# A change to a kernel

A Trainium2 kernel in raw Bass. Each change is traced through the code before it is run; then its result is given, and at the end why.

## The inputs

From the reference program:

~~~python
kernel_name = 'mk_decoder_postln_d1_seqx_r8_6ca796'
~~~

The reference program's inputs, by name, type and shape:

~~~text
x: float32 [32, 128, 128]
ctx_1024: float32 [32, 128, 128]
mask_BxS2_bf0: bool [32, 128]
L0_attn_wq: float32 [128, 128]
L0_attn_wk: float32 [128, 128]
L0_attn_wv: float32 [128, 128]
L0_attn_wo: float32 [128, 128]
L0_xattn_Wq: float32 [128, 128]
L0_xattn_bq: float32 [128]
L0_xattn_Wk: float32 [128, 128]
L0_xattn_bk: float32 [128]
L0_xattn_Wv: float32 [128, 128]
L0_xattn_bv: float32 [128]
L0_ffn_Wr: float32 [8, 128]
L0_ffn_br: float32 [8]
L0_ffn_W1: float32 [8, 512, 128]
L0_ffn_b1: float32 [8, 512]
L0_ffn_W2: float32 [8, 128, 512]
L0_ffn_b2: float32 [8, 128]
L0_ffn_gamma: float32 [128]
L0_ffn_beta: float32 [128]
~~~

## The kernel

This version passes the check below. Parts that the changes do not touch are left out, as marked.

~~~python
from contextlib import ExitStack
import concourse.bass as bass
from concourse import mybir
def decoder_layer(nc, x, ctx_1024, mask, wq, wk, wv, wo, Wq, bq, Wk, bk, Wv, bv,
                  Wr, br, W1, b1, W2, b2, gamma, beta, out):
    F32, BF16, F16 = mybir.dt.float32, mybir.dt.bfloat16, mybir.dt.float16
    U8, U32, I32 = mybir.dt.uint8, mybir.dt.uint32, mybir.dt.int32
    ALU, ACT, AX = mybir.AluOpType, mybir.ActivationFunctionType, mybir.AxisListType
    B, P, D = x.shape
    H, HD = 16, D // 16
    E, F = W1.shape[0], W1.shape[1]
    FC = F // P
    TB = 4
    T = B // TB
    NT = TB * P
    HS = 32
    HG = D // HS
    X_SCALE = 8.0
    NEG = -1e30
    ROUND = 1.5 * 2.0 ** 23
    A_STEPS, B_STEPS, C_STEPS = 86, 64, 96
    CREDIT = 16
    ctx = ExitStack()
    with ctx:
        def sb(name, shape, dt=F32):
            return ctx.enter_context(nc.sbuf_tensor(name, shape, dt))
        counters = []
        def sem(name):
            s = ctx.enter_context(nc.semaphore(name))
            counters.append(s)
            return s
        def after(eng, s, n):
            eng.wait_ge(s, n + CREDIT)
        def after_dma(eng, s, n):
            eng.wait_ge(s, 16 * (n + CREDIT))
        class Chain:
            def __init__(self, eng, s):
                self.eng, self.s, self.n, self.turn = eng, s, 0, 0
            def __call__(self, instruction):
                instruction.then_inc(self.s, 1)
                self.n += 1
            def settle(self):
                self.eng.wait_ge(self.s, self.n + self.turn)
        X = sb("X", [P, B, D])
        Y = sb("Y", [P, B, D])
# ... lines 46 to 53 left out
        W_T = sb("W_T", [P, 3, D])
        b_qkv = sb("b_qkv", [P, 3, D])
# ... lines 56 to 74 left out
        ident = sb("ident", [P, P])
        ident16 = sb("ident16", [P, P], BF16)
        ones = sb("ones", [P, P])
        sel = sb("sel", [3 * E, E, P], BF16)
        diag = sb("diag", [3 * E, 3, E])
        half = sb("half", [P, B])
        mask8 = sb("mask8", [B, P], U8)
        mask_f = sb("mask_f", [B, P])
        mask_neg = sb("mask_neg", [P, B])
# ... lines 84 to 86 left out
        PS = ctx.enter_context(nc.psum_tensor("PS", [P, 8, 512], F32))
        x_in = ctx.enter_context(nc.semaphore("x_in"))
        w_in = ctx.enter_context(nc.semaphore("w_in"))
        xw_in = ctx.enter_context(nc.semaphore("xw_in"))
        ffn_in = ctx.enter_context(nc.semaphore("ffn_in"))
        out_done = ctx.enter_context(nc.semaphore("out_done"))
        consts = ctx.enter_context(nc.semaphore("consts"))
        prep_pe = ctx.enter_context(nc.semaphore("prep_pe"))
        prep_dve = ctx.enter_context(nc.semaphore("prep_dve"))
        prep_act = ctx.enter_context(nc.semaphore("prep_act"))
        prep_pool = ctx.enter_context(nc.semaphore("prep_pool"))
        w_abs_ready = ctx.enter_context(nc.semaphore("w_abs_ready"))
        w_split = ctx.enter_context(nc.semaphore("w_split"))
        b1_psum = ctx.enter_context(nc.semaphore("b1_psum"))
        dve_chain = ctx.enter_context(nc.semaphore("dve_chain"))
        act_chain = ctx.enter_context(nc.semaphore("act_chain"))
        pool_chain = ctx.enter_context(nc.semaphore("pool_chain"))
# ... lines 104 to 139 left out
        yq_f = sb("yq_f", [P, TB, D])
# ... lines 141 to 149 left out
        shuffle = nc.dram_tensor("shuffle", [B, H, P, HD], F32, kind="Internal").ap()
# ... lines 151 to 174 left out
        cs = sb("cs", [P, TB, D])
        x1T = sb("x1T", [P, TB, P])
        cT = sb("cT", [P, TB, P])
        Qa = sb("Qa", [P, 4, H, HS])
        Ka = sb("Ka", [P, 4, H, HS])
        Va = sb("Va", [P, 8, H, HD + 1])
        QT = sb("QT", [P, 2, HG, P])
        KT = sb("KT", [P, 4, HG, P])
        QmT = sb("QmT", [P, 2, HG, P])
        m2 = sb("m2", [P, 4, H])
        PT = W1_raw[:].rearrange("p (a h) q -> p a h q", a=2)
        sum2 = sb("sum2", [P, H])
        rsum2 = sb("rsum2", [P, H])
        att2 = sb("att2", [P, TB, D])
        z2 = sb("z2", [P, TB, D])
        bn2 = sb("bn2", [P, TB, 6])
        mv2 = sb("mv2", [P, TB, 2])
        ve2 = sb("ve2", [P, TB])
        rstd2 = sb("rstd2", [P, TB])
# ... lines 194 to 197 left out
        x1T_ready = sem("x1T_ready")
        cT_ready = sem("cT_ready")
        proj_psum = sem("proj_psum")
        qkva_ready = sem("qkva_ready")
        qT_psum = sem("qT_psum")
        kT_psum = sem("kT_psum")
        qT_ready = sem("qT_ready")
        kT_ready = sem("kT_ready")
        score_psum = sem("score_psum")
        max_done = sem("max_done")
        m_ready = sem("m_ready")
        qmT_psum = sem("qmT_psum")
        qmT_ready = sem("qmT_ready")
        scoreT_psum = sem("scoreT_psum")
        p_ready = sem("p_ready")
        pv_psum = sem("pv_psum")
        att_ready = sem("att_ready")
        ve2_ready = sem("ve2_ready")
        rstd2_ready = sem("rstd2_ready")
# ... lines 217 to 270 left out
        stored = sem("stored")
        def bc(ap, n):
            return ap.unsqueeze(2).broadcast_to((ap.shape[0], ap.shape[1], n))
        def batch(t, i):
            return bass.ds(TB * t + i, 1)
        def tile(t):
            return bass.ds(TB * t, TB)
        def turns(eng, lag, body, chain=None, steps=0):
            for u in range(lag):
                body(u, u % 2, lambda l, u=u: 0 <= u - l < T)
            with eng.Fori(0, (T - lag) // 2) as pair:
                if chain:
                    first = chain.n
                    chain.turn = pair * steps
                for v in range(2):
                    body(2 * pair + (lag + v), (lag + v) % 2, lambda l: True)
            if chain:
                made = chain.n - first
                assert made == steps, f"the loop makes {made} steps"
                chain.turn = 0
                chain.n += made * ((T - lag) // 2 - 1)
            for u in range(T, T + lag):
                body(u, u % 2, lambda l, u=u: 0 <= u - l < T)
        NC = E * FC
        def prepared(g):
            return (1, g + 2) if g + 2 < E else (0, g + 2 - E)
        block = ctx.enter_context(nc.Block())
        def bcast_dma(eng, dst, src, s):
            eng.dma_start(dst, src.rearrange("(a n) -> a n", a=1).broadcast_to((P, src.shape[0]))).then_inc(s, 16)
        @block.sync
        def _(sp):
# ... lines 302 to 322 left out
            bcast_dma(sp, bet[:], beta, ffn_in)
            def a_turn(u, parity, there):
                for j in range(TB):
                    l, i = divmod(j - 2, TB)
# ... lines 327 to 345 left out
        def _(pool):
# ... lines 347 to 349 left out
            ch(pool.memset(sel[:], 1.0))
            pool.memset(ones[:], 1.0).then_inc(consts, 1)
            pool.memset(half[:], -0.5).then_inc(consts, 1)
            ch.settle()
            for m in (ident, ident16):
                pool.affine_select(out=m[:], in_=m[:], compare_op=ALU.not_equal, fill=1.0, base=0,
                                   pattern=[[-1, P]], channel_multiplier=1).then_inc(consts, 1)
            pool.iota(eiota[:], pattern=[[0, TB], [1, E]], base=0, channel_multiplier=0,
                      allow_small_or_imprecise_dtypes=True).then_inc(consts, 1)
            ch(pool.memset(diag[:], 0.0))
            ch.settle()
# ... lines 361 to 366 left out
            ch(pool.tensor_tensor(diag[:, 0, :], diag[:, 0, :], diag[:, 2, :], ALU.add))
            ch.settle()
            pool.tensor_tensor(sel[:], bc(diag[:, 0, :], P), sel[:], ALU.mult).then_inc(consts, 1)
            ch(pool.memset(Qa[:], 0.0))
            ch(pool.memset(Ka[:], 0.0))
            ch.settle()
            pool.memset(Qa[:, :, :, HD + 1], 1.0).then_inc(consts, 1)
            pool.memset(Ka[:, :, :, HD], 1.0).then_inc(consts, 1)
            pool.memset(Va[:, :, :, HD], 1.0).then_inc(consts, 1)
            pool.memset(xa[:, :, D - 1], 1.0).then_inc(consts, 1)
            pool.wait_ge(prep_dve, 3)
            pool.tensor_tensor(rms1[:], ssq1[:], half[:], ALU.pow).then_inc(prep_pool, 1)
            pool.wait_ge(w_abs_ready, 1)
            pool.partition_all_reduce(w_top_abs[:], w_top_abs[:], P, bass.bass_isa.ReduceOp.max).then_inc(prep_pool, 1)
            def a_turn(u, parity, there):
                for j in range(TB):
                    k = TB * u + j
# ... lines 384 to 401 left out
                    if j == 3 and there(1):
                        after(pool, ms2_ready, u)
                        pool.tensor_tensor(rms2[:], ms2[:], half[:, 0:TB], ALU.pow).then_inc(rms2_ready, 1)
                    if j == 2 and there(2):
                        after(pool, ve1_ready, u - 1)
                        pool.tensor_tensor(rstd1[:], ve1[:], half[:, 0:TB], ALU.pow).then_inc(rstd1_ready, 1)
            turns(pool, 2, a_turn)
            def b_turn(u, parity, there):
                if there(0):
                    after(pool, x1_ready, u + 1)
                    after(pool, x1T_psum, u)
                    pool.tensor_copy(x1s[:], X[:, tile(u), :]).then_inc(x1s_ready, 1)
                if there(2):
                    after(pool, ve2_ready, u - 1)
                    pool.tensor_tensor(rstd2[:], ve2[:], half[:, 0:TB], ALU.pow).then_inc(rstd2_ready, 1)
            turns(pool, 2, b_turn)
            def c_turn(u, parity, there):
                for n in range(NC):
                    if n % FC == 2:
                        split_tile, e = prepared(n // FC)
                        if there(split_tile):
                            i = E * (u - split_tile) + e
                            after(pool, xe_ready, i + 1)
                            after(pool, h_psum, FC * (i - 3))
                            pool.tensor_tensor(spare_pool[:], half[:, 0:1], half[:, 0:1], ALU.mult)
                            pch(pool.tensor_scalar(x_hi[:, e % 4, :], xe[:, e % 2, :], 1.0, None, ALU.mult))
                            pch.settle()
                            pool.tensor_tensor(x_lo[:, e % 4, :], xe[:, e % 2, :], x_hi[:, e % 4, :],
                                               ALU.subtract).then_inc(xsplit_ready, 1)
                    if n == 7 and there(2):
                        after(pool, ve3_ready, u - 1)
                        pool.tensor_tensor(rstd3[:], ve3[:], half[:, 0:TB], ALU.pow).then_inc(rstd3_ready, 1)
                    if n == 15 and there(2):
                        after(pool, ve4_ready, u - 1)
                        pool.tensor_tensor(rstd4[:], ve4[:], half[:, 0:TB], ALU.pow).then_inc(rstd4_ready, 1)
            pch = ch
            turns(pool, 2, c_turn, ch, 2 * E)
        @block.tensor
        def _(pe):
            pe.wait_ge(consts, 10)
            pe.wait_ge(prep_dve, 1)
            pe.matmul(PS[:, 0, 0:4], ones[:], w_abs[:], start=True, stop=True).then_inc(prep_pe, 1)
            pe.transpose(PS[:, 1, 0:B], mask_f[:], ident[0:B, 0:B]).then_inc(prep_pe, 1)
            pe.wait_ge(prep_dve, 4)
            for n in range(4):
# ... lines 447 to 452 left out
            pe.wait_ge(ffn_in, 16 * 10)
            pe.transpose(PS[:, 7, 0:E * FC], b1_rows[:], ident[0:E * FC, 0:E * FC]).then_inc(b1_psum, 1)
            pe.wait_ge(prep_dve, 7)
            for g in range(E * FC // 4):
# ... lines 457 to 461 left out
                last.then_inc(prep_pe, 1)
            pe.transpose(PS[:, 6, 0:E], Wr_raw[:], ident[0:E, 0:E]).then_inc(prep_pe, 1)
            pe.wait_ge(prep_act, 12)
            pe.wait_ge(w_split, E)
            def a_turn(u, parity, there):
                if there(0):
                    after(pe, xq_ready, u + 1)
# ... lines 469 to 473 left out
                def project(j):
                    if there(0):
                        after(pe, qkv_ready, TB * u + j - 1)
                        pe.matmul(PS[:, 1 + j % 2, 0:3 * D], xqT[:, j, :],
                                  w_intT[:, 0:3, :].rearrange("p a d -> p (a d)"),
                                  start=True, stop=True).then_inc(qkv_psum, 1)
                project(0)
                project(1)
# ... lines 482 to 498 left out
            def b_turn(u, parity, there):
                if there(0):
                    after(pe, x1s_ready, u + 1)
                    after(pe, qmT_ready, TB * u - 3)
                    for i in range(TB):
                        last = pe.transpose(PS[:, 4, i * P:(i + 1) * P], x1s[:, i, :], ident[:])
                    last.then_inc(x1T_psum, 1)
                    after_dma(pe, ctx_in, u + 1)
                    after(pe, kT_ready, TB * u - 1)
                    for i in range(TB):
                        last = pe.transpose(PS[:, 5, i * P:(i + 1) * P], cs[:, i, :], ident[:])
                    last.then_inc(cT_psum, 1)
                for j in range(TB):
                    k = TB * u + j
                    l, i = divmod(j - 2, TB)
                    if there(-l):
                        after(pe, qT_ready, k - 1)
                        after(pe, kT_ready, k - 1)
                        for a in range(2):
                            after(pe, p_ready, 2 * (k - 5) + a + 1)
                            after(pe, max_done, 2 * (k - 3) + a + 1)
                            for g in range(HG):
                                for h in (2 * a, 2 * a + 1):
                                    rows = slice(HS * h, HS * h + HS)
                                    last = pe.matmul(PS[:, h, g * P:(g + 1) * P], QT[rows, i % 2, g, :],
                                                     KT[rows, i, g, :], start=True, stop=True)
                            last.then_inc(score_psum, 1)
                    if there(0):
                        if j == 0:
                            after(pe, x1T_ready, u + 1)
                            after(pe, cT_ready, u + 1)
                        after(pe, qkva_ready, k)
                        pe.matmul(PS[:, 6, 0:D], x1T[:, j, :], W_T[:, 0, :], start=True, stop=True)
                        pe.matmul(PS[:, 6, D:3 * D], cT[:, j, :], W_T[:, 1:3, :].rearrange("p a d -> p (a d)"),
                                  start=True, stop=True).then_inc(proj_psum, 1)
                    l, i = divmod(j - 1, TB)
                    if there(-l):
                        after(pe, qkva_ready, k)
                        after(pe, qmT_ready, k - 3)
                        after(pe, kT_ready, k - 1)
                        for g in range(HG):
                            last = pe.transpose(PS[:, 4, g * P:(g + 1) * P],
                                                Qa[:, i, g * HG:(g + 1) * HG, :].rearrange("p h r -> p (h r)"), ident[:])
                        last.then_inc(qT_psum, 1)
                        for g in range(HG):
                            last = pe.transpose(PS[:, 5, g * P:(g + 1) * P],
                                                Ka[:, i, g * HG:(g + 1) * HG, :].rearrange("p h r -> p (h r)"), ident[:])
                        last.then_inc(kT_psum, 1)
                    l, i = divmod(j - 3, TB)
                    if there(-l):
                        after(pe, m_ready, k - 2)
                        after(pe, qT_ready, k if there(-((j - 1) // TB)) else B)
                        after(pe, qmT_ready, k - 3)
                        for g in range(HG):
                            last = pe.transpose(PS[:, 4, g * P:(g + 1) * P],
                                                Qa[:, i, g * HG:(g + 1) * HG, :].rearrange("p h r -> p (h r)"), ident[:])
                        last.then_inc(qmT_psum, 1)
                    l, i = divmod(j - 4, TB)
                    if there(-l):
                        after(pe, qmT_ready, k - 3)
                        for a in range(2):
                            after(pe, max_done, 2 * (k - 2) + a + 1 if there(-((j - 2) // TB)) else 2 * B)
                            after(pe, p_ready, 2 * (k - 5) + a + 1)
                            for g in range(HG):
                                for h in (2 * a, 2 * a + 1):
                                    rows = slice(HS * h, HS * h + HS)
                                    last = pe.matmul(PS[:, h, g * P:(g + 1) * P], KT[rows, i, g, :],
                                                     QmT[rows, i % 2, g, :], start=True, stop=True)
                            last.then_inc(scoreT_psum, 1)
                    l, i = divmod(j - 5, TB)
                    if there(-l):
                        after(pe, p_ready, 2 * (k - 4))
                        after(pe, att_ready, k - 5)
                        for h in range(H):
                            last = pe.matmul(PS[:, 7, h * (HD + 1):(h + 1) * (HD + 1)], PT[:, i % 2, h, :],
                                             Va[:, (TB * parity + j - 5) % 8, h, :], start=True, stop=True)
                        last.then_inc(pv_psum, 1)
            turns(pe, 2, b_turn)
            after(pe, att_ready, B)
            def c_turn(u, parity, there):
                def down(n, lag):
                    i = NC * (u - lag) + n
                    after(pe, h_lo_ready, i + 1)
                    o = PS[:, 4 + (parity - lag) % 2, :]
                    pe.matmul(o, W2_hi[:, n, :], h_hi[:, n % 4, :], start=False, stop=False)
                    pe.matmul(o, W2_hi[:, n, :], h_lo[:, n % 4, :], start=False, stop=False)
                    pe.matmul(o, W2_lo[:, n, :], h_hi[:, n % 4, :], start=False,
                              stop=(n == NC - 1)).then_inc(down_done, 1)
                for n in range(NC):
# ... lines 588 to 592 left out
                    if there(1):
# ... lines 594 to 600 left out
                        pe.matmul(PS[:, n % 4, :], W1_lo[:, n, :], x_hi[:, e % 4, :], start=False,
                                  stop=True).then_inc(h_psum, 1)
                    if n < 2:
                        if there(2):
# ... lines 605 to 643 left out
        def _(act):
# ... lines 645 to 656 left out
            act.wait_ge(prep_pe, 13)
            act.copy(Wr_T[:], PS[:, 6, 0:E]).then_inc(prep_act, 1)
            act.wait_ge(prep_dve, 6)
            def a_turn(u, parity, there):
                if there(0):
                    after(act, xqT_psum, u + 1)
                    after(act, qkv_psum, TB * u)
                    act.copy(xqT[:].rearrange("p a d -> p (a d)"), PS[:, 0, 0:256].bitcast(BF16)).then_inc(xqT_ready, 1)
                for j in range(TB):
                    if there(0):
                        k = TB * u + j
                        after(act, qkv_psum, k + 1)
                        after(act, av_prod, k - 1)
                        act.copy(qkv[:, j % 2, :], PS[:, 1 + j % 2, 0:3 * D]).then_inc(qkv_ready, 1)
                    l, i = divmod(j - 1, TB)
                    l = -l
                    if there(l):
# ... lines 674 to 676 left out
                        act.activation(E1[:, i % 2, :], S1d[:, i % 2, :], ACT.Exp,
                                       scale=c_qk[:, batch(u - l, i)]).then_inc(e1_ready, 1)
                    if j == 3 and there(1):
                        after_dma(act, y_in, TB * u)
                        after(act, ms2_ready, u - 1)
                        act.activation(ysq[:], Y[:, tile(u - 1), :], ACT.Square).then_inc(ysq_ready, 1)
                    if j == 1 and there(2):
                        after(act, yqT_psum, u - 1)
                        after(act, wo_psum, u - 2)
                        act.copy(yqT[:].rearrange("p a d -> p (a d)"), PS[:, 3, 0:256].bitcast(BF16)).then_inc(yqT_ready, 1)
            turns(act, 2, a_turn)
            def b_turn(u, parity, there):
                if there(0):
                    after(act, x1T_psum, u + 1)
                    after(act, proj_psum, TB * u)
                    act.copy(x1T[:].rearrange("p a d -> p (a d)"), PS[:, 4, :]).then_inc(x1T_ready, 1)
                    after(act, cT_psum, u + 1)
                    act.copy(cT[:].rearrange("p a d -> p (a d)"), PS[:, 5, :]).then_inc(cT_ready, 1)
                for j in range(TB):
                    k = TB * u + j
                    l, i = divmod(j - 1, TB)
                    if there(-l):
                        after(act, qT_psum, k)
                        after(act, score_psum, 2 * (k - 2))
                        act.copy(QT[:, i % 2, :, :].rearrange("p a d -> p (a d)"), PS[:, 4, :]).then_inc(qT_ready, 1)
                        after(act, kT_psum, k)
                        after(act, scoreT_psum, 2 * (k - 4))
                        act.copy(KT[:, i, :, :].rearrange("p a d -> p (a d)"), PS[:, 5, :]).then_inc(kT_ready, 1)
                    l, i = divmod(j - 3, TB)
                    if there(-l):
                        after(act, qmT_psum, k - 2)
                        act.copy(QmT[:, i % 2, :, :].rearrange("p a d -> p (a d)"), PS[:, 4, :]).then_inc(qmT_ready, 1)
                    l, i = divmod(j - 4, TB)
                    if there(-l):
                        after(act, pv_psum, k - 5)
                        for a in range(2):
                            after(act, scoreT_psum, 2 * (k - 4) + a + 1)
                            act.activation(PT[:, i % 2].rearrange("p (g h) q -> p h g q", g=HG)[:, 2 * a:2 * a + 2],
                                           PS[:, 2 * a:2 * a + 2, :].rearrange("p h (g q) -> p h g q", g=HG),
                                           ACT.Exp, scale=HD ** -0.5).then_inc(p_ready, 1)
            turns(act, 2, b_turn)
            def c_turn(u, parity, there):
                for n in range(NC):
                    if there(1):
                        i = NC * (u - 1) + n
                        after(act, h_psum, i + 1)
                        after(act, down_done, i - 3)
                        act.activation(h_hi[:, n % 4, :], PS[:, n % 4, :], ACT.Relu).then_inc(h_hi_ready, 1)
                    if n == 2 and there(2):
                        after(act, down_done, NC * (u - 1))
                        after(act, y3_psum, u - 2)
                        act.activation(oT, PS[:, 4 + parity, :], ACT.Copy, scale=o_scale[:]).then_inc(oT_ready, 1)
                    if n == 9 and there(0):
                        after(act, xaT_psum, u + 1)
                        after(act, xe_ready, E * (u - 1))
                        act.activation(xaT[:, parity, :], PS[:, 7, :], ACT.Copy, scale=X_SCALE).then_inc(xaT_ready, 1)
                    if n == 17 and there(0):
                        after(act, gap_ready, u + 1)
                        act.activation(eg[:], gap[:], ACT.Exp, scale=1 / X_SCALE).then_inc(eg_ready, 1)
                    if n == 23 and there(0):
                        after(act, rwT_psum, u + 1)
                        act.copy(rwT[:, parity, :], PS[0:3 * E, 7, 0:256].bitcast(BF16)).then_inc(rwT_ready, 1)
            turns(act, 2, c_turn)
        @block.vector
        def _(dve):
            ch = Chain(dve, dve_chain)
            step, settle = ch, ch.settle
            def settle_apart():
                settle()
                dve.memset(spare[:], 0.0)
            dve.wait_ge(w_in, 16 * 5)
            step(dve.tensor_copy(mask_f[:], mask8[:]))
            settle()
            dve.tensor_reduce(w_abs[:], w_raw[:], AX.X, ALU.add, apply_absolute_value=True).then_inc(prep_dve, 1)
            dve.wait_ge(x_in, 64)
            dve.tensor_reduce(amax1[:], X[:], AX.X, ALU.max, apply_absolute_value=True).then_inc(prep_dve, 1)
            dve.wait_ge(prep_act, 1)
            step(dve.tensor_reduce(ssq1[:], sq_all[:], AX.X, ALU.add))
            settle()
            dve.tensor_scalar(ssq1[:], ssq1[:], 1.0 / D, 1e-6, ALU.mult, ALU.add).then_inc(prep_dve, 1)
            dve.wait_ge(prep_pe, 2)
            step(dve.tensor_scalar(w_mean[:], PS[:, 0, 0:4], 1.0 / (D * D), 1e-5, ALU.mult, ALU.max))
# ... lines 759 to 829 left out
            def norm_stats(z, bn, mv, ve, ready):
                for i in range(TB):
                    step(dve.bn_stats(bn[:, i, :], z[:, i, :]))
                settle_apart()
                for i in range(TB):
                    step(dve.bn_aggr(mv[:, i, :], bn[:, i, :]))
                settle()
                dve.tensor_scalar(ve[:], mv[:, :, 1], 1e-5, None, ALU.add).then_inc(ready, 1)
            def norm_apply(o, z, mv, rstd):
                for i in range(TB):
                    last = dve.tensor_scalar(o(i), z[:, i, :], mv[:, i, 0:1], rstd[:, i:i + 1], ALU.subtract, ALU.mult)
                    if i < TB - 1:
                        step(last)
                return last
            def a_turn(u, parity, there):
# ... lines 845 to 851 left out
                for j in range(TB):
# ... lines 853 to 882 left out
                    if j == 3 and there(1):
# ... lines 884 to 887 left out
                        settle()
                        dve.tensor_scalar(ms2[:], ssq2[:], 1.0 / D, 1e-6, ALU.mult, ALU.add).then_inc(ms2_ready, 1)
                    if j == 0 and there(2):
                        after(dve, rms2_ready, u - 1)
# ... lines 892 to 903 left out
                        settle()
                        dve.tensor_scalar(yq[:], yq_g[:], ROUND, -ROUND, ALU.add, ALU.add).then_inc(yq_ready, 1)
                    if j == 2 and there(2):
                        after(dve, wo_psum, u - 1)
# ... lines 908 to 913 left out
                    if j == 3 and there(2):
                        after(dve, rstd1_ready, u - 1)
                        norm_apply(lambda i: X[:, batch(u - 2, i), :], z1, mv1, rstd1).then_inc(x1_ready, 1)
            turns(dve, 2, a_turn, ch, A_STEPS)
            def b_turn(u, parity, there):
                for j in range(TB):
                    k = TB * u + j
                    l, i = divmod(j - 2, TB)
                    if there(-l):
                        for a in range(2):
                            after(dve, score_psum, 2 * (k - 2) + a + 1)
                            dve.tensor_reduce(m2[:, i, :].rearrange("p (g h) -> p h g", g=HG)[:, 2 * a:2 * a + 2],
                                              PS[:, 2 * a:2 * a + 2, :].rearrange("p h (g t) -> p h g t", g=HG),
                                              AX.X, ALU.max).then_inc(max_done, 1)
                        after(dve, max_done, 2 * (k - 1))
                        dve.tensor_scalar(Qa[:, i, :, HD], m2[:, i, :], -1.0, -0.1 * NEG, ALU.mult,
                                          ALU.min).then_inc(m_ready, 1)
                    if there(0):
                        after(dve, proj_psum, k + 1)
                        after(dve, qmT_psum, k - 3)
                        after(dve, pv_psum, k - 7)
                        p = PS[:, 6, 0:3 * D].rearrange("p (a h d) -> p a h d", a=3, h=H)
                        bb = b_qkv[:].rearrange("p a (h d) -> p a h d", h=H)
                        step(dve.tensor_tensor(Qa[:, j, :, 0:HD], p[:, 0], bb[:, 0], ALU.add))
                        step(dve.tensor_tensor(Va[:, TB * parity + j, :, 0:HD], p[:, 2], bb[:, 2], ALU.add))
                        step(dve.tensor_scalar(Ka[:, j, :, HD + 1], ones[:, 0:H], mask_neg[:, batch(u, j)], None, ALU.mult))
                        dve.tensor_tensor(Ka[:, j, :, 0:HD], p[:, 1], bb[:, 1], ALU.add).then_inc(qkva_ready, 1)
                    l, i = divmod(j - 6, TB)
                    if there(-l):
                        after(dve, pv_psum, k - 5)
                        o = PS[:, 7, 0:H * (HD + 1)].rearrange("p (h d) -> p h d", h=H)
                        step(dve.tensor_scalar(sum2[:], o[:, :, HD], 1e-30, None, ALU.max))
                        settle()
                        step(dve.reciprocal(rsum2[:], sum2[:]))
                        settle()
                        dve.tensor_tensor(att2[:, i, :].rearrange("p (h d) -> p h d", h=H), o[:, :, 0:HD],
                                          bc(rsum2[:], HD), ALU.mult).then_inc(att_ready, 1)
                    if j == 1 and there(2):
                        after(dve, att_ready, TB * (u - 1))
                        step(dve.tensor_tensor(z2[:], att2[:], X[:, tile(u - 2), :], ALU.add))
                        settle()
                        norm_stats(z2, bn2, mv2, ve2, ve2_ready)
                    if j == 3 and there(2):
                        after(dve, rstd2_ready, u - 1)
                        norm_apply(lambda i: X[:, batch(u - 2, i), :], z2, mv2, rstd2).then_inc(x2_ready, 1)
            turns(dve, 2, b_turn, ch, B_STEPS)
            after(dve, x2_ready, T)
            gb = gam[:].unsqueeze(1).broadcast_to((P, TB, D))
            be = bet[:].unsqueeze(1).broadcast_to((P, TB, D))
            def c_turn(u, parity, there):
                for n in range(NC):
                    if there(1):
                        after(dve, h_hi_ready, NC * (u - 1) + n + 1)
                        dve.scalar_tensor_tensor(h_lo[:, n % 4, :], PS[:, n % 4, :], 0.0, h_hi[:, n % 4, :],
                                                 ALU.max, ALU.subtract).then_inc(h_lo_ready, 1)
                    if n % FC == 1:
                        lag, e = prepared(n // FC)
# ... lines 971 to 1044 left out
_INS = ["x", "ctx_1024", "mask_BxS2_bf0", "L0_attn_wq", "L0_attn_wk", "L0_attn_wv", "L0_attn_wo",
        "L0_xattn_Wq", "L0_xattn_bq", "L0_xattn_Wk", "L0_xattn_bk", "L0_xattn_Wv", "L0_xattn_bv",
        "L0_ffn_Wr", "L0_ffn_br", "L0_ffn_W1", "L0_ffn_b1", "L0_ffn_W2", "L0_ffn_b2", "L0_ffn_gamma", "L0_ffn_beta"]
def kernel(**inputs):
# ... lines 1049 to 1054 left out
    for name in _INS:
        a = _np.ascontiguousarray(inputs[name])
        arrays[f"in_{name}_dram"] = a
        args.append(nc.dram_tensor(f"in_{name}_dram", a.shape, _mybir.dt.from_np(a.dtype), kind="ExternalInput").ap())
    args.append(nc.dram_tensor("out_dram", inputs["x"].shape, _mybir.dt.float32, kind="ExternalOutput").ap())
# ... lines 1060 to 1063 left out
~~~

## The check

Each version is built for the chip and then run in the instruction-level simulator with its race detector on. The run must end, and the outputs must be finite and agree with the reference within bounds. A version can fail by a data race, a semaphore race, a deadlock, NaN or inf, wrong values, a read of memory that it has not written, or a refusal by the build. The simulator fills memory that was never written with NaN and refuses most reads of bytes that still belong to an earlier tile.

## Change 1, to the kernel above

~~~diff
--- before.py
+++ after.py
@@ -13,12 +13,13 @@
     TB = 4
     T = B // TB
     NT = TB * P
-    HS = 32
-    HG = D // HS
+    HS = 64
+    HR = P // HS
+    HG = H // HR
     X_SCALE = 8.0
     NEG = -1e30
     ROUND = 1.5 * 2.0 ** 23
-    A_STEPS, B_STEPS, C_STEPS = 86, 64, 96
+    A_STEPS, B_STEPS, C_STEPS = 86, 80, 96
     CREDIT = 16
     ctx = ExitStack()
     with ctx:
@@ -175,18 +176,21 @@
         cs = sb("cs", [P, TB, D])
         x1T = sb("x1T", [P, TB, P])
         cT = sb("cT", [P, TB, P])
-        Qa = sb("Qa", [P, 4, H, HS])
-        Ka = sb("Ka", [P, 4, H, HS])
+        qk_f = sb("qk_f", [P, 2, 2, D])
+        qk_rest = sb("qk_rest", [P, 2, D])
+        QK = sb("QK", [P, 4, 2, H, HS], BF16)
         Va = sb("Va", [P, 8, H, HD + 1])
-        QT = sb("QT", [P, 2, HG, P])
-        KT = sb("KT", [P, 4, HG, P])
-        QmT = sb("QmT", [P, 2, HG, P])
-        m2 = sb("m2", [P, 4, H])
+        QT = sb("QT", [P, 2, HG, P], BF16)
+        KT = sb("KT", [P, 4, HG, P], BF16)
+        QmT = sb("QmT", [P, 2, HG, P], BF16)
+        m2 = sb("m2", [P, H])
+        m_neg = sb("m_neg", [P, H])
+        m_rest = sb("m_rest", [P, 1, H])
         PT = W1_raw[:].rearrange("p (a h) q -> p a h q", a=2)
         sum2 = sb("sum2", [P, H])
         rsum2 = sb("rsum2", [P, H])
         att2 = sb("att2", [P, TB, D])
-        z2 = sb("z2", [P, TB, D])
+        z2 = yq_f
         bn2 = sb("bn2", [P, TB, 6])
         mv2 = sb("mv2", [P, TB, 2])
         ve2 = sb("ve2", [P, TB])
@@ -198,7 +202,9 @@
         x1T_ready = sem("x1T_ready")
         cT_ready = sem("cT_ready")
         proj_psum = sem("proj_psum")
-        qkva_ready = sem("qkva_ready")
+        qkv_copied = sem("qkv_copied")
+        high_ready = sem("high_ready")
+        split_ready = sem("split_ready")
         qT_psum = sem("qT_psum")
         kT_psum = sem("kT_psum")
         qT_ready = sem("qT_ready")
@@ -291,6 +297,15 @@
                 chain.n += made * ((T - lag) // 2 - 1)
             for u in range(T, T + lag):
                 body(u, u % 2, lambda l, u=u: 0 <= u - l < T)
+        def slots(j, side, first, end, by=1):
+            return QK[:, j, side, :, 0:6 * HD].rearrange("p h (s d) -> p h s d", d=HD)[:, :, first:end:by, :]
+        def heads(ap):
+            return ap.rearrange("p (h d) -> p h d", h=H)
+        def banks(a):
+            return PS[:, 2 * a:2 * a + 2, :]
+        def half_heads(ap, a):
+            pat = "p (g r) q -> p r g q" if len(ap.shape) == 3 else "p (g r) -> p r g"
+            return ap[:, 8 * a:8 * a + 8].rearrange(pat, r=HR)
         NC = E * FC
         def prepared(g):
             return (1, g + 2) if g + 2 < E else (0, g + 2 - E)
@@ -367,11 +382,10 @@
             ch(pool.tensor_tensor(diag[:, 0, :], diag[:, 0, :], diag[:, 2, :], ALU.add))
             ch.settle()
             pool.tensor_tensor(sel[:], bc(diag[:, 0, :], P), sel[:], ALU.mult).then_inc(consts, 1)
-            ch(pool.memset(Qa[:], 0.0))
-            ch(pool.memset(Ka[:], 0.0))
+            ch(pool.memset(QK[:], 0.0))
             ch.settle()
-            pool.memset(Qa[:, :, :, HD + 1], 1.0).then_inc(consts, 1)
-            pool.memset(Ka[:, :, :, HD], 1.0).then_inc(consts, 1)
+            pool.memset(QK[:, :, 0, :, 6 * HD + 3], 1.0).then_inc(consts, 1)
+            pool.memset(QK[:, :, 1, :, 6 * HD:6 * HD + 3], 1.0).then_inc(consts, 1)
             pool.memset(Va[:, :, :, HD], 1.0).then_inc(consts, 1)
             pool.memset(xa[:, :, D - 1], 1.0).then_inc(consts, 1)
             pool.wait_ge(prep_dve, 3)
@@ -411,10 +425,32 @@
                     after(pool, x1_ready, u + 1)
                     after(pool, x1T_psum, u)
                     pool.tensor_copy(x1s[:], X[:, tile(u), :]).then_inc(x1s_ready, 1)
-                if there(2):
-                    after(pool, ve2_ready, u - 1)
-                    pool.tensor_tensor(rstd2[:], ve2[:], half[:, 0:TB], ALU.pow).then_inc(rstd2_ready, 1)
-            turns(pool, 2, b_turn)
+                for j in range(TB):
+                    k = TB * u + j
+                    if there(0):
+                        after(pool, split_ready, k)
+                        after(pool, high_ready, k + 1)
+                        for side in range(2):
+                            ch(pool.tensor_tensor(heads(qk_rest[:, side]), heads(qk_f[:, j % 2, side]),
+                                                  slots(j, side, 4, 5)[:, :, 0, :], ALU.subtract))
+                        ch.settle()
+                        pool.tensor_tensor(QK[:, j, 1, :, 6 * HD + 3], ones[:, 0:H],
+                                           mask_neg[:, batch(u, j)].broadcast_to((P, H)), ALU.mult)
+                        for side, (first, end, by) in enumerate(((1, 4, 2), (0, 2, 1))):
+                            for s in range(first, end, by):
+                                ch(pool.tensor_scalar(slots(j, side, s, s + 1)[:, :, 0, :],
+                                                      heads(qk_rest[:, side]), 1.0, None, ALU.mult))
+                        ch.settle()
+                        for side, low in enumerate((5, 2)):
+                            last = pool.tensor_tensor(slots(j, side, low, low + 1)[:, :, 0, :], heads(qk_rest[:, side]),
+                                                      slots(j, side, 1, 2)[:, :, 0, :], ALU.subtract)
+                            if side == 0:
+                                ch(last)
+                        last.then_inc(split_ready, 1)
+                    if j == 2 and there(2):
+                        after(pool, ve2_ready, u - 1)
+                        pool.tensor_tensor(rstd2[:], ve2[:], half[:, 0:TB], ALU.pow).then_inc(rstd2_ready, 1)
+            turns(pool, 2, b_turn, ch, 2 * TB * 7)
             def c_turn(u, parity, there):
                 for n in range(NC):
                     if n % FC == 2:
@@ -499,7 +535,7 @@
             def b_turn(u, parity, there):
                 if there(0):
                     after(pe, x1s_ready, u + 1)
-                    after(pe, qmT_ready, TB * u - 3)
+                    after(pe, qT_ready, TB * u - 1)
                     for i in range(TB):
                         last = pe.transpose(PS[:, 4, i * P:(i + 1) * P], x1s[:, i, :], ident[:])
                     last.then_inc(x1T_psum, 1)
@@ -508,6 +544,19 @@
                     for i in range(TB):
                         last = pe.transpose(PS[:, 5, i * P:(i + 1) * P], cs[:, i, :], ident[:])
                     last.then_inc(cT_psum, 1)
+                def spread(bank, j, side, ready):
+                    for g in range(HG):
+                        last = pe.transpose(PS[:, bank, g * 64:(g + 1) * 64].bitcast(BF16),
+                                            QK[:, j, side, HR * g:HR * g + HR, :].rearrange("p h r -> p (h r)"),
+                                            ident16[:])
+                    last.then_inc(ready, 1)
+                def half_scores(a, left, right, ready):
+                    for g in range(HG // 2):
+                        for r in range(HR):
+                            rows = slice(HS * r, HS * r + HS)
+                            last = pe.matmul(PS[:, 2 * a + r, g * P:(g + 1) * P], left[rows, HG // 2 * a + g, :],
+                                             right[rows, HG // 2 * a + g, :], start=True, stop=True)
+                    last.then_inc(ready, 1)
                 for j in range(TB):
                     k = TB * u + j
                     l, i = divmod(j - 2, TB)
@@ -517,62 +566,50 @@
                         for a in range(2):
                             after(pe, p_ready, 2 * (k - 5) + a + 1)
                             after(pe, max_done, 2 * (k - 3) + a + 1)
-                            for g in range(HG):
-                                for h in (2 * a, 2 * a + 1):
-                                    rows = slice(HS * h, HS * h + HS)
-                                    last = pe.matmul(PS[:, h, g * P:(g + 1) * P], QT[rows, i % 2, g, :],
-                                                     KT[rows, i, g, :], start=True, stop=True)
-                            last.then_inc(score_psum, 1)
+                            half_scores(a, QT[:, i % 2], KT[:, i], score_psum)
                     if there(0):
                         if j == 0:
                             after(pe, x1T_ready, u + 1)
                             after(pe, cT_ready, u + 1)
-                        after(pe, qkva_ready, k)
+                        after(pe, qkv_copied, k)
                         pe.matmul(PS[:, 6, 0:D], x1T[:, j, :], W_T[:, 0, :], start=True, stop=True)
                         pe.matmul(PS[:, 6, D:3 * D], cT[:, j, :], W_T[:, 1:3, :].rearrange("p a d -> p (a d)"),
                                   start=True, stop=True).then_inc(proj_psum, 1)
-                    l, i = divmod(j - 1, TB)
-                    if there(-l):
-                        after(pe, qkva_ready, k)
-                        after(pe, qmT_ready, k - 3)
-                        after(pe, kT_ready, k - 1)
-                        for g in range(HG):
-                            last = pe.transpose(PS[:, 4, g * P:(g + 1) * P],
-                                                Qa[:, i, g * HG:(g + 1) * HG, :].rearrange("p h r -> p (h r)"), ident[:])
-                        last.then_inc(qT_psum, 1)
-                        for g in range(HG):
-                            last = pe.transpose(PS[:, 5, g * P:(g + 1) * P],
-                                                Ka[:, i, g * HG:(g + 1) * HG, :].rearrange("p h r -> p (h r)"), ident[:])
-                        last.then_inc(kT_psum, 1)
                     l, i = divmod(j - 3, TB)
                     if there(-l):
                         after(pe, m_ready, k - 2)
-                        after(pe, qT_ready, k if there(-((j - 1) // TB)) else B)
-                        after(pe, qmT_ready, k - 3)
-                        for g in range(HG):
-                            last = pe.transpose(PS[:, 4, g * P:(g + 1) * P],
-                                                Qa[:, i, g * HG:(g + 1) * HG, :].rearrange("p h r -> p (h r)"), ident[:])
-                        last.then_inc(qmT_psum, 1)
-                    l, i = divmod(j - 4, TB)
+                        after(pe, qT_ready, k - 1 if there(-((j - 2) // TB)) else B)
+                        spread(4, i, 0, qmT_psum)
+                    l, i = divmod(j - 1, TB)
                     if there(-l):
-                        after(pe, qmT_ready, k - 3)
-                        for a in range(2):
+                        after(pe, split_ready, k)
+                        after(pe, kT_ready, k - 1)
+                        spread(5, i, 1, kT_psum)
+                    def half_outputs(a):
+                        l, i = divmod(j - 5, TB)
+                        if there(-l):
+                            after(pe, p_ready, 2 * (k - 5) + a + 1)
+                            after(pe, att_ready, k - 5)
+                            for h in range(8 * a, 8 * a + 8):
+                                last = pe.matmul(PS[:, 7, h * (HD + 1):(h + 1) * (HD + 1)], PT[:, i % 2, h, :],
+                                                 Va[:, (TB * parity + j - 5) % 8, h, :], start=True, stop=True)
+                            if a == 1:
+                                last.then_inc(pv_psum, 1)
+                    def half_shifted(a):
+                        l, i = divmod(j - 4, TB)
+                        if there(-l):
+                            after(pe, qmT_ready, k - 3)
                             after(pe, max_done, 2 * (k - 2) + a + 1 if there(-((j - 2) // TB)) else 2 * B)
                             after(pe, p_ready, 2 * (k - 5) + a + 1)
-                            for g in range(HG):
-                                for h in (2 * a, 2 * a + 1):
-                                    rows = slice(HS * h, HS * h + HS)
-                                    last = pe.matmul(PS[:, h, g * P:(g + 1) * P], KT[rows, i, g, :],
-                                                     QmT[rows, i % 2, g, :], start=True, stop=True)
-                            last.then_inc(scoreT_psum, 1)
-                    l, i = divmod(j - 5, TB)
+                            half_scores(a, KT[:, i], QmT[:, i % 2], scoreT_psum)
+                    half_outputs(0)
+                    half_shifted(0)
+                    l, i = divmod(j - 1, TB)
                     if there(-l):
-                        after(pe, p_ready, 2 * (k - 4))
-                        after(pe, att_ready, k - 5)
-                        for h in range(H):
-                            last = pe.matmul(PS[:, 7, h * (HD + 1):(h + 1) * (HD + 1)], PT[:, i % 2, h, :],
-                                             Va[:, (TB * parity + j - 5) % 8, h, :], start=True, stop=True)
-                        last.then_inc(pv_psum, 1)
+                        after(pe, qmT_ready, k - 2)
+                        spread(4, i, 0, qT_psum)
+                    half_shifted(1)
+                    half_outputs(1)
             turns(pe, 2, b_turn)
             after(pe, att_ready, B)
             def c_turn(u, parity, there):
@@ -694,26 +731,32 @@
                     act.copy(cT[:].rearrange("p a d -> p (a d)"), PS[:, 5, :]).then_inc(cT_ready, 1)
                 for j in range(TB):
                     k = TB * u + j
+                    if there(0):
+                        after(act, qkv_copied, k + 1)
+                        after(act, qmT_psum, k - 3)
+                        act.copy(slots(j, 0, 0, 5, 2), heads(qk_f[:, j % 2, 0]).unsqueeze(2).broadcast_to((P, H, 3, HD)))
+                        act.copy(slots(j, 1, 3, 6), heads(qk_f[:, j % 2, 1]).unsqueeze(2).broadcast_to((P, H, 3, HD))
+                                 ).then_inc(high_ready, 1)
+                    l, i = divmod(j - 3, TB)
+                    if there(-l):
+                        after(act, qmT_psum, k - 2)
+                        act.copy(QmT[:, i % 2].rearrange("p a d -> p (a d)"), PS[:, 4, :].bitcast(BF16)
+                                 ).then_inc(qmT_ready, 1)
+                    def half_exp(a):
+                        l, i = divmod(j - 4, TB)
+                        if there(-l):
+                            after(act, pv_psum, k - 5)
+                            after(act, scoreT_psum, 2 * (k - 4) + a + 1)
+                            act.activation(half_heads(PT[:, i % 2], a), banks(a).rearrange("p r (g q) -> p r g q", q=P),
+                                           ACT.Exp, scale=HD ** -0.5).then_inc(p_ready, 1)
+                    half_exp(0)
                     l, i = divmod(j - 1, TB)
                     if there(-l):
                         after(act, qT_psum, k)
                         after(act, score_psum, 2 * (k - 2))
-                        act.copy(QT[:, i % 2, :, :].rearrange("p a d -> p (a d)"), PS[:, 4, :]).then_inc(qT_ready, 1)
-                        after(act, kT_psum, k)
-                        after(act, scoreT_psum, 2 * (k - 4))
-                        act.copy(KT[:, i, :, :].rearrange("p a d -> p (a d)"), PS[:, 5, :]).then_inc(kT_ready, 1)
-                    l, i = divmod(j - 3, TB)
-                    if there(-l):
-                        after(act, qmT_psum, k - 2)
-                        act.copy(QmT[:, i % 2, :, :].rearrange("p a d -> p (a d)"), PS[:, 4, :]).then_inc(qmT_ready, 1)
-                    l, i = divmod(j - 4, TB)
-                    if there(-l):
-                        after(act, pv_psum, k - 5)
-                        for a in range(2):
-                            after(act, scoreT_psum, 2 * (k - 4) + a + 1)
-                            act.activation(PT[:, i % 2].rearrange("p (g h) q -> p h g q", g=HG)[:, 2 * a:2 * a + 2],
-                                           PS[:, 2 * a:2 * a + 2, :].rearrange("p h (g q) -> p h g q", g=HG),
-                                           ACT.Exp, scale=HD ** -0.5).then_inc(p_ready, 1)
+                        act.copy(QT[:, i % 2].rearrange("p a d -> p (a d)"), PS[:, 4, :].bitcast(BF16)
+                                 ).then_inc(qT_ready, 1)
+                    half_exp(1)
             turns(act, 2, b_turn)
             def c_turn(u, parity, there):
                 for n in range(NC):
@@ -918,26 +961,40 @@
             def b_turn(u, parity, there):
                 for j in range(TB):
                     k = TB * u + j
+                    def half_max(a):
+                        if there(-((j - 2) // TB)):
+                            after(dve, score_psum, 2 * (k - 2) + a + 1)
+                            dve.tensor_reduce(half_heads(m2[:], a), banks(a).rearrange("p r (g t) -> p r g t", t=P),
+                                              AX.X, ALU.max).then_inc(max_done, 1)
+                    half_max(0)
+                    if there(0):
+                        after(dve, proj_psum, k + 1)
+                        after(dve, pv_psum, k - 7)
+                        after(dve, split_ready, k - 1)
+                        p = PS[:, 6, 0:3 * D].rearrange("p (a d) -> p a d", a=3)
+                        step(dve.tensor_tensor(Va[:, TB * parity + j, :, 0:HD], heads(p[:, 2]), heads(b_qkv[:, 2]), ALU.add))
+                        dve.tensor_tensor(qk_f[:, j % 2], p[:, 0:2], b_qkv[:, 0:2], ALU.add).then_inc(qkv_copied, 1)
+                    half_max(1)
+                    l, i = divmod(j - 1, TB)
+                    if there(-l):
+                        after(dve, kT_psum, k)
+                        after(dve, scoreT_psum, 2 * (k - 4))
+                        dve.tensor_copy(KT[:, i].rearrange("p a d -> p (a d)"), PS[:, 5, :].bitcast(BF16)
+                                        ).then_inc(kT_ready, 1)
                     l, i = divmod(j - 2, TB)
                     if there(-l):
-                        for a in range(2):
-                            after(dve, score_psum, 2 * (k - 2) + a + 1)
-                            dve.tensor_reduce(m2[:, i, :].rearrange("p (g h) -> p h g", g=HG)[:, 2 * a:2 * a + 2],
-                                              PS[:, 2 * a:2 * a + 2, :].rearrange("p h (g t) -> p h g t", g=HG),
-                                              AX.X, ALU.max).then_inc(max_done, 1)
                         after(dve, max_done, 2 * (k - 1))
-                        dve.tensor_scalar(Qa[:, i, :, HD], m2[:, i, :], -1.0, -0.1 * NEG, ALU.mult,
-                                          ALU.min).then_inc(m_ready, 1)
-                    if there(0):
-                        after(dve, proj_psum, k + 1)
-                        after(dve, qmT_psum, k - 3)
-                        after(dve, pv_psum, k - 7)
-                        p = PS[:, 6, 0:3 * D].rearrange("p (a h d) -> p a h d", a=3, h=H)
-                        bb = b_qkv[:].rearrange("p a (h d) -> p a h d", h=H)
-                        step(dve.tensor_tensor(Qa[:, j, :, 0:HD], p[:, 0], bb[:, 0], ALU.add))
-                        step(dve.tensor_tensor(Va[:, TB * parity + j, :, 0:HD], p[:, 2], bb[:, 2], ALU.add))
-                        step(dve.tensor_scalar(Ka[:, j, :, HD + 1], ones[:, 0:H], mask_neg[:, batch(u, j)], None, ALU.mult))
-                        dve.tensor_tensor(Ka[:, j, :, 0:HD], p[:, 1], bb[:, 1], ALU.add).then_inc(qkva_ready, 1)
+                        parts3 = QK[:, i, 0, :, 6 * HD:6 * HD + 3]
+                        step(dve.tensor_scalar(m_neg[:], m2[:], -1.0, -0.1 * NEG, ALU.mult, ALU.min))
+                        settle()
+                        step(dve.tensor_copy(parts3[:, :, 0], m_neg[:]))
+                        settle()
+                        step(dve.tensor_tensor(m_rest[:, 0], m_neg[:], parts3[:, :, 0], ALU.subtract))
+                        settle()
+                        step(dve.tensor_copy(parts3[:, :, 1], m_rest[:, 0]))
+                        settle()
+                        dve.tensor_tensor(parts3[:, :, 2], m_rest[:, 0], parts3[:, :, 1], ALU.subtract
+                                          ).then_inc(m_ready, 1)
                     l, i = divmod(j - 6, TB)
                     if there(-l):
                         after(dve, pv_psum, k - 5)
~~~

### Trace

1. The hunks, in order.
- `HS` 32→64, `HR=2`, `HG=8`, `B_STEPS` 64→80.
- Buffers: `Qa`, `Ka` become `QK` [P,4,2,16,64] BF16. `qk_f`, `qk_rest`, `m_neg`, `m_rest` are new. `QT`, `KT`, `QmT` become BF16, `m2` has one slot, `z2 = yq_f`.
- Semaphores: `qkva_ready` goes; `qkv_copied`, `high_ready`, `split_ready` come.
- Helpers `slots`, `heads`, `banks`, `half_heads`.
- Pool: memsets of `QK`, a split per batch, `rstd2` moved to j==2, chain 2·TB·7.
- PE: `spread` (banks 4, 5), `half_scores` (banks 0–3), half outputs (bank 7), new order.
- ACT: high parts, `QmT`, half exps, `QT`. DVE: half maxima, `qk_f`, `KT` copy, three-part maximum.

2. Counts. D=128, H=16, HD=8. Pool makes 2 subtractions, 2+2 middle copies and 1 counted low part: 7 per batch, 56 per pair of turns, matching `2 * TB * 7`. DVE per j: one `Va`, four in the maximum chain, two in attention, 7·4=28. Plus 1+8 for `z2` and `norm_stats`, plus 3 in `norm_apply`: 40 per turn, 80 per pair. The asserts hold. `consts`: ones, half, two identities, iota, sel, two `QK` memsets, `Va`, `xa` make 10, as `pe.wait_ge(consts, 10)` asks.

3. Space. `QK` is 4·2·16·64·2=16384 bytes, equal to `Qa` plus `Ka`. `KT` stays 8192, `QT` and `QmT` 4096 each. New `qk_f` 2048 and `qk_rest` 1024 against `z2` 2048 removed; the small ones net −64. Growth is about 960 bytes; no total can be formed.

4. Is the arithmetic complete? Side 0 slots: 0,2,4 high, 1,3 middle, 5 low. Side 1: 0,1 middle, 2 low, 3–5 high. Products are hi·mid, mid·mid, hi·lo, mid·hi, hi·hi, lo·hi: the six leading terms. Columns 48–50 hold the maximum's parts against ones; column 51 is one against `mask_neg`; 52–63 stay zero from the memset. All 64 rows are written before use. The first scores include the parts left by batch b−4, as `Qa[..., HD]` was left before; the shift is per query, so softmax cancels it, and three parts carry the fp32 value.

5. Layout. A transpose of heads 2g, 2g+1 puts head r on rows 64r..64r+63. Scores of group 4a+g go to bank 2a+r, columns g·128. `half_heads` maps head 8a+2g+r to [r,g], which matches `banks(a)` for maxima and exps. The two row tiles write different banks; the Trainium skill, PSUM page, says different row tiles must not access one bank at once, and here they do not. `spread` writes 64 words per group, 8·64=512, one bank; unit step, even count, BF16 in and out, `ident16` BF16. The operands are legal.

6. Bank 4, does anything overwrite an uncopied transpose? At step k the PE writes qmT(k−3), then qT(k−1). qmT waits `qT_ready, k - 1`, so qT(k−2) is copied; qT waits `qmT_ready, k - 2`, so qmT(k−3) is copied. At k=2 no qmT exists, but the scores of batch 0 wait `qT_ready` 1. At j=0 x1T waits `qT_ready, TB*u - 1`, and the projection waits `x1T_ready` before qmT. In the drain at k=B+2, `there(0)` is false and the wait is `B`. Closed on every trip.

7. Bank 5: kT waits `kT_ready, k - 1`; cT waits `TB*u - 1`, and `cT_ready` precedes kT of that step. Bank 6: the projection waits `qkv_copied, k`, incremented after both reads by DVE. Bank 7: `half_outputs` waits `att_ready, k - 5`.

8. Banks 0–3. Scores of k−2 wait for exps `2 * (k - 5) + a + 1`, covering shifted scores of k−5. Shifted scores of k−4 wait `max_done, 2 * (k - 2) + a + 1`. For k=9, a=1: max_done 16 means both halves of batch 7. Each bank's turn is guarded.

9. `QK` slot reuse. ACT writes slot k%4 after `qmT_psum, k - 3`, the last transpose of batch k−4; qT and kT of that batch were earlier in the PE's order, where the Trainium skill states that MATMULs complete in program order. Pool writes the slot only after `high_ready, k + 1`, so inherits this, mask column included. DVE writes `parts3` of k−2 after its scores, which come after qT(k−2). qT(k−1) reads after `split_ready, k`, waited at kT just above.

10. Pool's own reads. `qk_rest` is settled before the middle copies, and the copies before the low subtraction. The next step rewrites `qk_rest` only past `split_ready, k`. The mask write carries no increment, yet each Q7 core starts the later low part only after its share of the mask, and that instruction's completion needs all eight cores.

11. `qk_f` parity: DVE writes after `split_ready, k - 1`, so batch k−2 has been split, and Pool had waited for ACT's `high_ready`. `KT` slot: `scoreT_psum, 2 * (k - 4)` covers batch k−5. `QT`: `score_psum, 2 * (k - 2)` covers k−3. `QmT` of k−2 follows qmT_psum issued after the shifted scores of k−4. `PT`: `pv_psum, k - 5` covers batch k−6. `Va`: `pv_psum, k - 7` covers batch k−8.

12. DVE chain: each of `m_neg`, first part, `m_rest`, second part is settled before its reader. One `m2` slot: its reader is settled before the next maxima.

13. Does the new order cycle? At step k PE needs `m_ready` k−2 and `split_ready` k, products of step k−1. ACT's high part needs DVE's `qkv_copied` k+1, which needs only the projection and `split_ready` k−1. qT(k−1) needs `QmT`, which ACT copies before its first exp. DVE's `KT` copy needs kT(k−1), issued before `half_outputs(0)`, which waits for DVE's att(k−6), whose pv finished at step k−1. `half_shifted(1)` needs `half_max(1)`, ahead of the `KT` copy. `rstd2` comes at j==2, after `ve2` at j==1 and before DVE's wait at j==3. No cycle is met, prologue included: at k=1 the negative counts stay above −16.

14. `z2 = yq_f`: the users of `yq_f` in a_turn, and whether `x1s` or another phase B buffer aliases it, lie in left-out lines. The first write comes at u=2 of phase B, behind attention results; nothing printed reads `yq_f` there.

15. Phase C: `att_ready, B` follows the last exps, `QT`, `QmT` and `KT` copies, so banks 0–7 are free.

16. Weighing: no fault on the printed lines. The riskiest new access is the alternating qmT and qT use of bank 4, closed by `after(pe, qmT_ready, k - 2)` and `after(pe, qT_ready, k - 1 ...)`. Left open are space and the alias. The forecast is a pass.

Verdict before the run: it passes the check (chance of passing: 83 in 100).

### Result

The version failed with a data race.

~~~text
PsumBankConflict: PSUM bank conflict (core 0): PE WRITE(PS) and the earlier Activation READ(PS) both use PSUM bank 4, partitions 0-31, and nothing orders them: the earlier instruction is Activation instruction #309 and engine PE is only synchronized with Activation instructions through #308.
Prior Instruction I-5494 : ACT TensorCopy wait:S[qmT_psum]>=47 out=[dt.bfloat16@QmT_set:[[2048, 128], [1, 1024]]] in=[dt.bfloat16@PS_set+4096:[[8192, 128], [1, 1024]]]  update:S[qmT_ready]++1
Current Instruction I-3252 :  PE Matmult wait:S[qT_ready]>=48 out=[dt.bfloat16@PS_set+4096:[[8192, 128], [1, 128]]] in=[dt.bfloat16@ident16_set:[[128, 128], [1, 128]], dt.bfloat16@QK_set+6144:[[8192, 128], [1, 128]]] start_tensor_calc=True stop_tensor_calc=True is_transpose=True tile_size=(128, 128) tile_position=(0, 0) 
~~~

## Trying a fix

The PE's wait `S[qT_ready]>=48` is 32 after `CREDIT`. Its operand `QK_set+6144` is slot 3 (3·2048), so this is `spread(4, i, 0, qmT_psum)` for batch 31, at k=34, where `there` is false and the count is `B`=32. The ACT read waits `qmT_psum>=47`, count 31: the `QmT` copy of batch 30, at k=33. Up to k=32 a qT transpose and its copy stand between two qmT uses of bank 4, but k=33 has no qT, so `B` was met by batch 31's `QT` copy at k=32, before the `QmT` copy. The PE's last wait on `qmT_ready`, at k=33, asks only 30. The change dropped `after(pe, qmT_ready, k - 3)`; restoring it there asks 31 at k=34, exactly that copy.

~~~diff
--- before.py
+++ after.py
@@ -580,4 +580,5 @@
                         after(pe, m_ready, k - 2)
                         after(pe, qT_ready, k - 1 if there(-((j - 2) // TB)) else B)
+                        after(pe, qmT_ready, k - 3)
                         spread(4, i, 0, qmT_psum)
                     l, i = divmod(j - 1, TB)
~~~

At k=34 the PE now waits for the copy of batch 30, which ACT makes at k=33 from a transpose already issued, so no cycle arises. On earlier trips that copy precedes the awaited `QT` copy, so the wait asks nothing new. No counted step or space changes. The remaining drain, phase C and the numeric bounds were not reached and could hide a second fault; a pass is likely. Chance of passing: 87 in 100.

The patched version passed the check.

The run confirms that the restored wait closes the bank 4 conflict at k=34 and that nothing fails behind it in the simulator; the patched version was not run on a chip. It cures the fault: the new wait orders the `QmT` copy of batch 30 before the overwrite. On the earlier trips the existing waits already implied it, so no overlap and no part of the change is given up.

## Why change 1 failed

The rule comes from the message and the PSUM page of the Trainium skill alike: a PE write and an ACT read of one bank and quadrant must be ordered. `m_ready` comes from DVE and does not order ACT's copy. Before the change, a direct wait on `qmT_ready` in the qmT block gave that order on every trip, whether or not a qT transpose stood in between.

On a chip an overlap raises `PSUM_COLLISION` with wrong reads, and an early overwrite spoils batch 30; whether the timing meets it is not run.

The trace in hindsight. Step 6 went wrong. It closed with "In the drain at k=B+2, `there(0)` is false and the wait is `B`. Closed on every trip." It named the very trip that fails, but checked only that qT was copied. It assumed that `qT_ready` also stands for the earlier `QmT` copy, which holds only when a qT transpose lies between two qmT transposes.

Running k=33 would have shown it: `l, i = divmod(j - 1, TB)` at j=1 gives l=0, `there(0)` is false, so `after(pe, qmT_ready, k - 2)` is skipped.

The removed line `after(pe, qmT_ready, k - 3)` in the old qmT block was in the diff, and no step listed what it had guarded; the patched version has it back. Step 16 repeated the error with "no fault on the printed lines". It named the right bank as riskiest but closed it with two waits: the drain skips the first, and the second, `B` at k=34, does not cover the `QmT` copy of batch 30. The counts in steps 2 and 3 recount correctly. Step 13's "needs only the projection and `split_ready` k−1" leaves out DVE's `after(dve, pv_psum, k - 7)` and the `half_max(0)` ahead of it, which make no cycle.

To carry over. When a change removes a direct wait because another stage's wait implies it, run the trips, in the prologue and in the drain, in which that stage is skipped by its `there` guard, and check each overwrite of the shared buffer or PSUM bank against the last reader there.
